# A change to a kernel

A Trainium2 kernel in raw Bass. Each change is traced through the code before it is run; then its result is given, and at the end why.

## The inputs

From the reference program:

~~~python
kernel_name = 'mk_adaln_d1_jaxref_r8_f5c877'
~~~

The reference program's inputs, by name, type and shape:

~~~text
L0_attn_x: float32 [8, 256, 128]
L0_attn_Wq: float32 [16, 128, 64]
L0_attn_Wk: float32 [16, 128, 64]
L0_attn_Wv: float32 [16, 128, 64]
L0_attn_Wp: float32 [1024, 128]
L0_attn_bp: float32 [128]
L0_attn_rel_table: float32 [33, 16]
L0_ffn_Wr: float32 [128, 8]
L0_ffn_br: float32 [8]
L0_ffn_W1: float32 [8, 128, 512]
L0_ffn_b1: float32 [8, 512]
L0_ffn_W2: float32 [8, 512, 128]
L0_ffn_b2: float32 [8, 128]
L0_ffn_gamma: float32 [128]
L0_ffn_beta: float32 [128]
L0_ffn_token_mask: int32 [4, 256]
L0_c: float32 [8, 128]
L0_wmod: float32 [128, 768]
~~~

## The kernel

This version passes the check below. Parts that the changes do not touch are left out, as marked.

~~~python
import concourse.bass as bass
from concourse import mybir
from contextlib import ExitStack
def adaln_attention_moe_kernel(nc, x, Wq, Wk, Wv, Wp, bp, rel_table, Wr, br, W1, b1, W2, b2,
                               gamma, beta, c, wmod, out):
    f32 = mybir.dt.float32
    f32r = mybir.dt.float32r
    bf16 = mybir.dt.bfloat16
    i32 = mybir.dt.int32
    ALU = mybir.AluOpType
    ACT = mybir.ActivationFunctionType
    X = mybir.AxisListType.X
    B, T, C = x.shape
    H, _, D = Wq.shape
    E, _, F = W1.shape
    P = 128
    REL = 16
    NT = B * T // P
    TPB = T // P
# ... lines 20 to 23 left out
    HG = 4
    NHG = H // HG
    GROUPS = B * NHG
    UNROLL = 2 * NHG
    FT = F // P
    EPS = 1e-5
# ... lines 30 to 34 left out
    MODS = 6
    SA, CA, GA, SB, CB, GB = range(MODS)
    ctx = ExitStack()
    with ctx:
        def sb(name, shape, dt=f32, within=ctx):
            return within.enter_context(nc.sbuf_tensor(name, shape, dt))
        def sem(name):
            return ctx.enter_context(nc.semaphore(name))
        mod_dram = nc.dram_tensor("mod_dram", [B, MODS * C], f32, kind="Internal").ap()
        band_dram = nc.dram_tensor("band_dram", [H, BAND], f32, kind="Internal").ap()
        xe_dram = nc.dram_tensor("xe_dram", [SLOTS, C], f32, kind="Internal").ap()
# ... lines 46 to 52 stand in the diff
        beta_bc = sb("beta_bc", [P, C])
        br_bc = sb("br_bc", [P, E])
# ... lines 55 to 57 left out
        stats = sb("stats", [P, NT, 6])
        mv = sb("mv", [P, NT, 2])
# ... lines 60 to 68 stand in the diff
        rv = sb("rv", [P, 12, NT])
        M1, M2, BEST, E1, W0, W1_, SL, SE, G1, G2, ONEP, SPARE = range(12)
        masks = sb("masks", [P, 2, NT, E], bf16)
# ... lines 72 to 82 left out
        HI, LO = 0, 1
        attn = ExitStack()
# ... lines 85 to 92 left out
        h2_cur = sb("h2_cur", [P, TPB, C], f32, attn)
        h2T = sb("h2T", [P, T], f32, attn)
        stats2 = sb("stats2", [P, TPB, 6], f32, attn)
# ... lines 96 to 109 stand in the diff
        pT1 = sb("pT1", [P, 2, 2, HG, P], f32r, attn)
        uT = sb("uT", [P, 2, 2, HG, T], f32r, attn)
        band = sb("band", [H, BAND], f32, attn)
# ... lines 113 to 120 stand in the diff
        w2_sb = sb("w2_sb", [P, E, FT, C])
        y_got = [sb(f"y_got{k}", [P, NT, C]) for k in range(2)]
        xe_sb = sb("xe_sb", [P, E // 2, 5, C])
        xeT = sb("xeT", [P, E // 2, 2 * CAP])
# ... lines 125 to 131 stand in the diff
        ld_w1, ld_w2 = sem("ld_w1"), sem("ld_w2")
        zero_set, zero_st = sem("zero_set"), sem("zero_st")
        id_set, id_made, band_made = sem("id_set"), sem("id_made"), sem("band_made")
        const_made = sem("const_made")
        silu_exp, silu_made = sem("silu_exp"), sem("silu_made")
        mod_ready, modrow_made, st_mod, ld_mod0, ld_modr = (
            sem(n) for n in ("mod_ready", "modrow_made", "st_mod", "ld_mod0", "ld_modr"))
        wt_ready, wt_high, wt_copied = sem("wt_ready"), sem("wt_high"), sem("wt_copied")
        stats_made, hn_chain = sem("stats_made"), sem("hn_chain")
        hr_high, hr_low, hTk_high, hTq_made = sem("hr_high"), sem("hr_low"), sem("hTk_high"), sem("hTq_made")
        k_high, t_high, u_high = sem("k_high"), sem("t_high"), sem("u_high")
        hn_made = sem("hn_made")
        hcur_made, hT_ready, hT_copied = sem("hcur_made"), sem("hT_ready"), sem("hT_copied")
        k_ready, k_copied = sem("k_ready"), sem("k_copied")
        s_ready, biased, expd, normed = sem("s_ready"), sem("biased"), sem("expd"), sem("normed")
        t_ready, t_copied = sem("t_ready"), sem("t_copied")
        u_ready, u_copied = sem("u_ready"), sem("u_copied")
        o_ready, oT_copied = sem("o_ready"), sem("oT_copied")
        oN_ready, h2_made = sem("oN_ready"), sem("h2_made")
        h2T_ready, h2T_copied = sem("h2T_ready"), sem("h2T_copied")
        lg_ready, lg_copied = sem("lg_ready"), sem("lg_copied")
# ... lines 153 to 160 stand in the diff
        masks_made, prefix_ready = sem("masks_made"), sem("prefix_ready")
        sel_made, pos_ready = sem("sel_made"), sem("pos_ready")
        idx_made, scattered = sem("idx_made"), sem("scattered")
        ld_xe = [sem(f"ld_xe{q}") for q in range(E // 2)]
        x_ready, x_copied = sem("x_ready"), sem("x_copied")
        f_ready, gelu_done = sem("f_ready"), sem("gelu_done")
        y_ready, y_copied = sem("y_ready"), sem("y_copied")
        st_y = [sem(f"st_y{r}") for r in range(2)]
        gathered = sem("gathered")
        out_made, st_out = sem("out_made"), sem("st_out")
        block = ctx.enter_context(nc.Block())
# ... lines 172 to 178 stand in the diff
            return slice(q % 2 + 8 * (q // 2 % 2), q % 2 + 8 * (q // 2 % 2) + 7, 2)
        class Links:
            def __init__(self, eng, chain, base=0, alone=False):
                self.eng, self.chain, self.count, self.alone = eng, chain, base, alone
            def __call__(self, ins):
                self.count = self.count + 1
                ins.then_inc(self.chain, 1)
                self.eng.wait_ge(self.chain, reached(self.eng, self.count) if self.alone else self.count)
        def rsqrt_steps(linked, scalar_op, tensor_op, y, a, var, out_):
            for k in range(NEWTON):
                linked(tensor_op(a, y, y, op=ALU.mult))
                linked(tensor_op(a, a, var, op=ALU.mult))
                linked(scalar_op(a, a, -0.5, 1.5, op0=ALU.mult, op1=ALU.add))
                linked(tensor_op(out_ if k == NEWTON - 1 else y, a, y, op=ALU.mult))
        wait_register = {}
        def reached(eng, value):
            if not isinstance(value, int):
                if eng not in wait_register:
                    wait_register[eng] = eng.alloc_register("reached")
                eng.reg_mov(wait_register[eng], value)
                value = wait_register[eng]
            eng.wait_ge(id_made, 1)
            return value
# ... lines 202 to 204 left out
        def w_at(at):
            return at // NHG
        def has(at, lag):
            return 0 <= at - lag < GROUPS
# ... lines 209 to 217 left out
        def _(sp):
            sp.dma_start(cT[:, :], c.rearrange("b k -> k b"), allow_slow_non_contiguous=True).then_inc(ld_c, 16)
# ... lines 220 to 238 stand in the diff
            sp.dma_start(b2_bc[:, :, :], b2.partition_broadcast(P)).then_inc(ld_small, 16)
            sp.dma_start(wr_sb[:, :], Wr).then_inc(ld_small, 16)
            sp.dma_start(b1_sb[:, :, :], b1.rearrange("e (f p) -> p e f", p=P), allow_slow_non_contiguous=True).then_inc(ld_small, 16)
            sp.wait_ge(zero_set, 1)
# ... lines 243 to 245 left out
            sp.dma_start(ye_dram[TRASH:TRASH + 1, :], zeros[0:1, 0:C]).then_inc(zero_st, 16)
            sp.wait_ge(lg_copied, B + 1)
            sp.dma_start(w1_sb[:, :, :], W1.rearrange("e c f -> c e f")).then_inc(ld_w1, 16)
            sp.dma_start(w2_sb[:, :, :, :], W2.rearrange("e (f p) c -> p e f c", p=P)).then_inc(ld_w2, 16)
            sp.wait_ge(scattered, 2 * NT * 16)
# ... lines 251 to 260 left out
            for s in range(4):
                sp.wait_ge(out_made, s + 1)
                sp.dma_start(out.rearrange("b (t p) n -> p (b t) n", p=P)[:, 4 * s:4 * s + 4, :],
                             y_got[1][:, 4 * s:4 * s + 4, :]).then_inc(st_out, 16)
            sp.wait_ge(st_out, 64)
        @block.gpsimd
        def _(pool):
            nc.gpsimd.memset(ident[:, :], 0.0).then_inc(id_set, 1)
            nc.gpsimd.memset(ones_bf[:, :], 1.0).then_inc(const_made, 1)
            pool.wait_ge(id_set, 1)
            nc.gpsimd.affine_select(out=ident[:, :], in_=ident[:, :], compare_op=ALU.not_equal,
# ... lines 272 to 277 stand in the diff
                                    ).then_inc(const_made, 1)
            nc.gpsimd.iota(slot_base[:, :, :], [[0, NT], [CAP, E]], base=-TRASH, channel_multiplier=0,
# ... lines 280 to 285 left out
            t_, s_ = nc.gpsimd.tensor_tensor, nc.gpsimd.tensor_scalar
            def input_of(b):
                links = Links(pool, hn_chain, 4 * (b - 1))
                hb, xb = hn[:, 2 * b:2 * b + TPB, :], xr[:, 2 * b:2 * b + TPB, :]
                def each(ap):
                    return ap[:, 2 * b:2 * b + TPB].unsqueeze(2).to_broadcast([P, TPB, C])
                links(t_(hb, xb, each(mv[:, :, 0]), op=ALU.subtract))
                links(t_(hb, hb, each(rstd[:, :]), op=ALU.mult))
# ... lines 294 to 315 stand in the diff
                if has(at, LAG_S):
                    n, r = m - LAG_S, at % 2
                    for k, (lo, hi) in enumerate(((0, P), (P, P + T))):
                        pool.wait_ge(inv_made, reached(pool, 2 * n + k + 1))
# ... lines 320 to 337 stand in the diff
            pool.wait_ge(zero_st, 80)
            for t in range(NT):
# ... lines 340 to 346 left out
            for t in range(NT):
                for k in range(2):
                    nc.gpsimd.indirect_dma_start(
                        out=y_got[k][:, t, :], out_offset=None, in_=ye_dram,
                        in_offset=bass.IndirectOffsetOnAxis(ap=idx[:, k, t:t + 1], axis=0),
                        bounds_check=SLOTS, oob_is_err=False
# ... lines 353 to 373 stand in the diff
                        return
                    n, r = m - LAG_S, at % 2
                    for k in ks:
# ... lines 377 to 379 left out
                        nc.scalar.activation(part, part, ACT.Exp, scale=-1.0,
                                             bias=rowmin[:, r, k:k + 1],
# ... lines 382 to 391 left out
                def u_part(k):
# ... lines 393 to 398 left out
                    nc.scalar.activation(uT[:, at % 2, HI, 2 * k:2 * k + 2, :].rearrange("p h t -> p (h t)"),
                                         banks[:, KU[k], :], ACT.Copy).then_inc(u_high, 1)
# ... lines 401 to 408 left out
                if has(at, 0):
                    for k in range(2):
                        act.wait_ge(k_ready, 2 * m + k + 1)
                        if at >= 2:
                            act.wait_ge(s_ready, 3 * (m - 2) + 3)
# ... lines 414 to 420 stand in the diff
            attention(act, step)
            act.wait_ge(top_made, 1)
            nc.scalar.activation(rv[:, E1, :], rv[:, SPARE, :], ACT.Exp).then_inc(e1_made, 1)
            for e in range(E):
                for f in range(FT):
# ... lines 426 to 428 left out
                    nc.scalar.activation(gT[:, e % 2, f, :], banks[:, 2 + f, 0:CAP], ACT.Gelu,
                                         bias=b1_sb[:, e, f:f + 1]).then_inc(gelu_done, 1)
        @block.tensor
        def _(pe):
# ... lines 433 to 435 left out
            def weights(q):
                for g in range(4):
                    out_ = banks[:, 4 + q % 4, g * P:(g + 1) * P]
                    if q < 6:
                        gg = 4 * (q % 2) + g
                        last = tr(out_, wqkv[:, q // 2, 2 * gg:2 * gg + 2, :].rearrange("p h d -> p (h d)"),
                                  ident[:, :])
                        continue
# ... lines 444 to 452 stand in the diff
            pe.wait_ge(ld_mod, 16)
            for k, (lo, hi) in enumerate(((0, 512), (512, MODS * C))):
                mm(banks[0:B, k, 0:hi - lo], silu[:, 1, :], wmod_sb[:, lo:hi],
                   start=True, stop=True).then_inc(mod_ready, 1)
            pe.wait_ge(ld_w, 32)
# ... lines 458 to 467 stand in the diff
                return mm(out_, l(LO), r(HI), start=False, stop=stop)
            def step(m, at, w):
                def scores(k):
                    if not has(at, LAG_S):
                        return
                    n, r, par = m - LAG_S, at % 2, (at - LAG_S) // NHG % 2
                    if k == 0:
                        pe.wait_ge(k_copied, 2 * n + 2)
                        if (at - LAG_S) % NHG == 0:
                            pe.wait_ge(hTq_made, 2 * w + 2)
# ... lines 478 to 484 left out
                def transposed(k):
# ... lines 486 to 492 left out
                    for q in range(4):
                        if k < 2:
                            h, t = 2 * k + q // 2, q % 2
                            src = S2[:, r, h, 0:P] if t == 0 else S2[:, r, h, P:2 * P]
                        else:
                            src = S2[:, r, q, 2 * P:3 * P]
                        last = tr(banks[:, TP[(3 * (at - LAG_T) + k) % 2], q * P:(q + 1) * P], src, ident[:, :])
                    last.then_inc(t_ready, 1)
                def weighted(k):
                    if not has(at, LAG_U):
# ... lines 503 to 508 stand in the diff
                    else:
                        pe.wait_ge(u_copied, 2 * (m - 5) + k + 1)
                    mm3(banks[:, KU[k], :], lambda a: h_r[:, par, a, 0, :],
                        lambda a: pT0[:, r, a, 2 * k:2 * k + 2, :], True, False)
# ... lines 513 to 536 stand in the diff
                                  ident[:, :])
# ... lines 538 to 543 stand in the diff
                    for j in range(HG):
                        last = mm3(banks[:, OB, 0:T], lambda a: G_r[:, a, HG * g + j, :],
# ... lines 546 to 559 stand in the diff
                        elif at >= 1:
                            pe.wait_ge(k_copied, 2 * (m - 1) + k + 1)
                        for j in range(2):
                            last = mm3(banks[:, KU[k], j * T:(j + 1) * T],
# ... lines 564 to 576 stand in the diff
                mm(banks[:, 0, 0:3 * E], ones_bf[:, :], cnt_bf[:, :, :].rearrange("p a e -> p (a e)"),
                   start=True, stop=True).then_inc(count_ready, 1)
            def prefix(bank, mask):
                out_ = banks[:, bank, 0:NT * E].rearrange("p (t e) -> p t e", e=E)
# ... lines 581 to 630 left out
        def _(dve):
            v = nc.vector
            link = Links(dve, dve_chain)
            def rsqrt(linked, out_, var, n):
                y, a = nwt[:, 1, 0:n], nwt[:, 2, 0:n]
                linked(v.tensor_scalar(nwt[:, 0, 0:n], var, EPS, None, op0=ALU.add))
                linked(v.tensor_scalar(a.bitcast(i32), nwt[:, 0, 0:n].bitcast(i32), 1, None,
                                       op0=ALU.logical_shift_right))
# ... lines 639 to 645 stand in the diff
            v.tensor_tensor(silu[:, 1, :], cT[:, :], silu[:, 2, :], op=ALU.mult).then_inc(silu_made, 1)
# ... lines 647 to 658 left out
            far = T - REL - 1
# ... lines 660 to 674 stand in the diff
                v.scalar_tensor_tensor(half[:, LO, heads_of(q - 6), :],
                                       banks[:, 4 + q % 4, :].rearrange("p (g n) -> p g n", g=4),
                                       SCALE if q < 10 else 1.0,
                                       half[:, HI, heads_of(q - 6), :].bitcast(f32),
                                       op0=ALU.mult, op1=ALU.subtract).then_inc(wt_copied, 1)
            dve.wait_ge(ld_mod0, 16)
            for t in range(TPB):
                last = v.tensor_scalar(hn[:, t, :], xr[:, t, :], mv[:, t, 0:1], rstd_all[:, t:t + 1],
# ... lines 683 to 716 stand in the diff
                        return
                    n, r, g = m - LAG_S, at % 2, (at - LAG_S) % NHG
                    if at - LAG_S >= 2 and k == 0:
                        dve.wait_ge(t_ready, 3 * (m - 4) + 3)
                    bank = SP_[(3 * at + k) % 2]
                    dve.wait_ge(s_ready, reached(dve, 3 * n + k + 1))
                    if k == 0:
                        parts = [(banks[:, bank, h * P:(h + 1) * P], S2[:, r, h, 0:P],
                                  bias_sb[:, HG * g + h, P:T], h) for h in range(HG)]
                    else:
                        parts = [(banks[:, bank, (h % 2) * T:(h % 2 + 1) * T], S2[:, r, h, P:P + T],
                                  bias_sb[:, HG * g + h, :], HG + h) for h in (2 * k - 2, 2 * k - 1)]
                    for src, dst, row, col in parts:
                        v.tensor_tensor_reduce(out=dst, in0=src, in1=row, scale=-1.0, scalar=3e38,
                                               op0=ALU.add, op1=ALU.min,
                                               accum_out=rowmin[:, r, col:col + 1]).then_inc(biased, 1)
                def low(dst, src, high):
                    return v.tensor_tensor(dst, src, high.bitcast(f32), op=ALU.subtract)
# ... lines 735 to 741 left out
                def u_low(k):
                    if not has(at, LAG_U):
                        return
                    dve.wait_ge(u_high, 2 * (m - LAG_U) + k + 1)
                    part = [uT[:, at % 2, a, 2 * k:2 * k + 2, :].rearrange("p h t -> p (h t)") for a in (HI, LO)]
                    low(part[LO], banks[:, KU[k], :], part[HI]).then_inc(u_copied, 1)
                def inverse(k):
                    if not has(at, LAG_S):
                        return
# ... lines 751 to 792 stand in the diff
                    v.tensor_tensor(gtmp[:, 0, :, :],
# ... lines 794 to 816 stand in the diff
            dve.wait_ge(const_made, 8)
            def r(k):
                return rt[:, k, :, :]
# ... lines 820 to 823 left out
            def best(src, m_, oh):
                link(v.tensor_reduce(tok(m_), src, axis=X, op=ALU.max))
                link(v.tensor_tensor(r(SCORE), src, tok_e(m_), op=ALU.is_equal))
# ... lines 827 to 834 stand in the diff
            link(v.tensor_scalar(tok(ONEP), tok(E1), 1.0, None, op0=ALU.add))
# ... lines 836 to 962 left out
~~~

## The check

Each version is built for the chip and then run in the instruction-level simulator with its race detector on. The run must end, and the outputs must be finite and agree with the reference within bounds. A version can fail by a data race, a semaphore race, a deadlock, NaN or inf, wrong values, a read of memory that it has not written, or a refusal by the build. The simulator fills memory that was never written with NaN and refuses most reads of bytes that still belong to an earlier tile.

## Change 1, to the kernel above

~~~diff
--- before.py
+++ after.py
@@ -46,7 +46,7 @@
         ye_dram = nc.dram_tensor("ye_dram", [SLOTS + 1, C], f32, kind="Internal").ap()
         ident = sb("ident", [P, P])
         xr = sb("xr", [P, NT, C])
-        hn = sb("hn", [P, NT, C])
+        hn = sb("hn", [P, NT + TPB, C])
         mod = sb("mod", [P, B, MODS, C])
         bp_bc = sb("bp_bc", [P, C])
         gamma_bc = sb("gamma_bc", [P, C])
@@ -60,9 +60,9 @@
         rstd = sb("rstd", [P, NT])
         rstd_all = sb("rstd_all", [P, NT])
         NEWTON = 3
-        LN2_POOL_LINKS = 1 + 4 * NEWTON + 3
+        LN2_POOL_LINKS = 2
         nwt = sb("nwt", [P, 3, NT])
-        lg = sb("lg", [P, NT, E])
+        lg = sb("lg", [P, TPB + NT, E])
         zeros = sb("zeros", [P, 640])
         rt = sb("rt", [P, 12, NT, E])
         LG2, OH1, OH2, SCORE, KEY, SEL, SLOT, MASKED, PREF, EQF, TMP, LOWFIRST = range(12)
@@ -96,14 +96,18 @@
         mv2 = sb("mv2", [P, TPB, 2], f32, attn)
         nw2 = sb("nw2", [P, 4, TPB], f32, attn)
         gtmp = sb("gtmp", [P, 2, TPB, C], f32, attn)
+        h_cur = sb("h_cur", [P, TPB, C], f32, attn)
+        hTk = sb("hTk", [P, 2, 2, T], f32r, attn)
         start = ExitStack()
         wqkv = sb("wqkv", [P, 3, H, D], f32, start)
+        wqT = sb("wqT", [P, H // 2, C], f32, start)
+        wkT = sb("wkT", [P, H // 2, C], f32, start)
+        wmod_sb = sb("wmod_sb", [P, MODS * C], f32, start)
+        modrow = sb("modrow", [B, MODS, C], f32, start)
+        wvT = sb("wvT", [P, H // 2, C], f32, start)
         wp_sb = sb("wp_sb", [P, H // 2, C], f32, start)
-        wT = sb("wT", [P, 3, H // 2, C], f32, start)
         start.close()
-        h_cur = sb("h_cur", [P, TPB, C], f32, attn)
         h_r = sb("h_r", [P, 2, 2, TPB, C], f32r, attn)
-        hTk = sb("hTk", [P, 2, 2, T], f32r, attn)
         hTq = sb("hTq", [P, 2, 2, T], f32r, attn)
         kT = sb("kT", [P, 2, 2, HG, T], f32r, attn)
         pT0 = sb("pT0", [P, 2, 2, HG, T], f32r, attn)
@@ -113,8 +117,6 @@
         tabT = sb("tabT", [H, 2 * REL + 1], f32, attn)
         cT = sb("cT", [P, B], f32, attn)
         silu = sb("silu", [P, 3, B], f32, attn)
-        wmod_sb = sb("wmod_sb", [P, MODS * C], f32, attn)
-        modrow = sb("modrow", [B, MODS, C], f32, attn)
         gsign = sb("gsign", [B, 2, C], f32, attn)
         attn.close()
         w1_sb = sb("w1_sb", [P, E, F])
@@ -125,7 +127,8 @@
         gT = sb("gT", [P, 2, FT, CAP])
         y_sb = sb("y_sb", [P, 2, 3, C])
         banks = ctx.enter_context(nc.psum_tensor("banks", [P, 8, 512], f32))
-        KU, SP_, TP, OB, AUX = (0, 1), (2, 3), (4, 5), 6, 7
+        KU, SP_, TP, OB, AUX, HT0 = (0, 1), (2, 3), (4, 5), 6, 7, 2
+        ld_x0 = sem("ld_x0")
         ld_x, ld_w, ld_wp, ld_c, ld_mod, ld_tab, ld_small, ld_bias, st_band = (
             sem(n) for n in ("ld_x", "ld_w", "ld_wp", "ld_c", "ld_mod", "ld_tab", "ld_small",
                              "ld_bias", "st_band"))
@@ -153,8 +156,8 @@
         inv_made = sem("inv_made")
         dve_chain = sem("dve_chain")
         ln2_pool, ln2_dve = sem("ln2_pool"), sem("ln2_dve")
-        attn_made, x2_made, guess_made, h2_kept = (
-            sem("attn_made"), sem("x2_made"), sem("guess_made"), sem("h2_kept"))
+        attn_made, x2_made, norm2_made, h2_kept = (
+            sem("attn_made"), sem("x2_made"), sem("norm2_made"), sem("h2_kept"))
         pool_chain = sem("pool_chain")
         top_made, e1_made = sem("top_made"), sem("e1_made")
         search_chain, counted, count_ready = sem("search_chain"), sem("counted"), sem("count_ready")
@@ -172,7 +175,8 @@
         def both(ap):
             return ap.unsqueeze(1).to_broadcast([P, TPB, C])
         LAG_S, LAG_T, LAG_U, LAG_O = 2, 3, 4, 5
-        STEPS = GROUPS + 2 * NHG
+        G_IN_STEP = ((10, 11), (12, 13))
+        STEPS = GROUPS + 2 * NHG + 1
         def flip(ap):
             return ap.rearrange("p (t n) -> p t n", n=P)[:, :, ::-1]
         def heads_of(q):
@@ -220,19 +224,21 @@
             sp.dma_start(wmod_sb[:, :], wmod).then_inc(ld_mod, 16)
             sp.dma_start(wqkv[:, 0, :, :], Wq.rearrange("h c d -> c h d")).then_inc(ld_w, 16)
             sp.dma_start(wqkv[:, 1, :, :], Wk.rearrange("h c d -> c h d")).then_inc(ld_w, 16)
+            x_tiles = x.rearrange("b (t p) n -> p (b t) n", p=P)
+            sp.dma_start(xr[:, TPB:, :], x_tiles[:, TPB:, :]).then_inc(ld_x, 16)
             sp.dma_start(wqkv[:, 2, :, :], Wv.rearrange("h c d -> c h d")).then_inc(ld_wp, 16)
             sp.dma_start(wp_sb[:, :, :], Wp.rearrange("(g p) n -> p g n", p=P)).then_inc(ld_wp, 16)
             sp.wait_ge(modrow_made, 1)
             sp.dma_start(mod_dram, modrow[:, :, :].rearrange("b a n -> b (a n)")).then_inc(st_mod, 16)
             sp.wait_ge(st_mod, 16)
-            sp.dma_start(mod[:, 0, :, :].rearrange("p a n -> p (a n)"), mod_dram[0, :].partition_broadcast(P)
+            sp.dma_start(mod[:, 0:2, :, :].rearrange("p b a n -> p b (a n)"), mod_dram[0:2, :].partition_broadcast(P)
                          ).then_inc(ld_mod0, 16)
             sp.wait_ge(band_made, 1)
             sp.dma_start(band_dram, band[:, :]).then_inc(st_band, 16)
             sp.wait_ge(st_band, 16)
             sp.dma_start(bias_sb[:, :, :], bass.AP(band_dram.tensor, 0, [[1, P], [BAND, H], [1, T]])
                          ).then_inc(ld_bias, 16)
-            sp.dma_start(mod[:, 1:, :, :].rearrange("p b a n -> p b (a n)"), mod_dram[1:, :].partition_broadcast(P)
+            sp.dma_start(mod[:, 2:, :, :].rearrange("p b a n -> p b (a n)"), mod_dram[2:, :].partition_broadcast(P)
                          ).then_inc(ld_modr, 16)
             for dst, src in ((gamma_bc, gamma), (beta_bc, beta), (br_bc, br)):
                 sp.dma_start(dst[:, :], src.partition_broadcast(P)).then_inc(ld_small, 16)
@@ -272,6 +278,7 @@
                                     fill=1.0, base=0, pattern=[[-1, P]], channel_multiplier=1
                                     ).then_inc(id_made, 1)
             nc.gpsimd.memset(zeros[:, :], 0.0).then_inc(zero_set, 1)
+            nc.gpsimd.memset(h2_cur[:, :, :], 0.0).then_inc(h2_made, 1)
             pool.wait_ge(const_made, 1)
             nc.gpsimd.affine_select(out=before_bf[:, :], in_=ones_bf[:, :], compare_op=ALU.is_gt,
                                     fill=0.0, base=0, pattern=[[1, P]], channel_multiplier=-1
@@ -294,22 +301,18 @@
                 links(t_(hb, hb, both(mod[:, b, CA, :]), op=ALU.mult))
                 links(t_(hb, hb, both(mod[:, b, SA, :]), op=ALU.add))
             def step(m, at, w):
-                if at % NHG == 0 and has(at, 0):
-                    pool.wait_ge(hT_copied, reached(pool, w + 1))
-                    if w_at(at) >= 2:
-                        pool.wait_ge(s_ready, reached(pool, 3 * (m - 5) + 3))
-                    for k in (HI, LO):
-                        nc.gpsimd.tensor_copy(hTq[:, w_at(at) % 2, k, :].rearrange("p (t n) -> p t n", n=P),
-                                              flip(hTk[:, w_at(at) % 2, k, :].bitcast(f32))).then_inc(hTq_made, 1)
                 if at == 0:
                     pool.wait_ge(stats_made, 1)
+                    pool.wait_ge(ld_mod0, 16)
+                if at == 1:
                     pool.wait_ge(ld_modr, 16)
                 b = w - 2
-                if at % NHG == 2 and w_at(at) >= 2:
-                    links = Links(pool, ln2_pool, LN2_POOL_LINKS * b, alone=True)
+                late = w_at(at) >= 2
+                links = Links(pool, ln2_pool, LN2_POOL_LINKS * b, alone=True)
+                def mods(k):
+                    return mod[:, bass.ds(b, 1), k, :].to_broadcast([P, TPB, C])
+                if at % NHG == 2 and late:
                     xb = xr[:, bass.ds(2 * b, TPB), :]
-                    def mods(k):
-                        return mod[:, bass.ds(b, 1), k, :].to_broadcast([P, TPB, C])
                     pool.wait_ge(attn_made, reached(pool, b + 1))
                     links(t_(gtmp[:, 1, :, :], gtmp[:, 0, :, :], mods(GA), op=ALU.mult))
                     t_(xb, xb, gtmp[:, 1, :, :], op=ALU.add).then_inc(x2_made, 1)
@@ -320,18 +323,24 @@
                         part = S2[:, r, :, lo:hi]
                         t_(part, part, rowinv[:, r, HG * k:HG * k + HG].unsqueeze(2)
                            .to_broadcast([P, HG, hi - lo]), op=ALU.mult).then_inc(normed, 1)
+                if at % NHG == 0 and has(at, 0):
+                    pool.wait_ge(hT_copied, reached(pool, w + 1))
+                    if w_at(at) >= 2:
+                        pool.wait_ge(s_ready, reached(pool, 3 * (m - 5) + 3))
+                    for k in (HI, LO):
+                        nc.gpsimd.tensor_copy(hTq[:, w_at(at) % 2, k, :].rearrange("p (t n) -> p t n", n=P),
+                                              flip(hTk[:, w_at(at) % 2, k, :].bitcast(f32))).then_inc(hTq_made, 1)
                 if at < B - 1:
                     input_of(at + 1)
-                if at % NHG == 2 and w_at(at) >= 2:
-                    pool.wait_ge(guess_made, reached(pool, b + 1))
-                    rsqrt_steps(links, s_, t_, nw2[:, 1, :], nw2[:, 2, :], nw2[:, 3, :], nw2[:, 1, :])
-                    links(t_(gtmp[:, 0, :, :], xb, mv2[:, :, 0].unsqueeze(2).to_broadcast([P, TPB, C]),
-                             op=ALU.subtract))
-                    links(t_(gtmp[:, 1, :, :], gtmp[:, 0, :, :],
-                             nw2[:, 1, :].unsqueeze(2).to_broadcast([P, TPB, C]), op=ALU.mult))
-                    links(t_(gtmp[:, 0, :, :], gtmp[:, 1, :, :], mods(CB), op=ALU.mult))
-                    t_(h2_cur[:, :, :], gtmp[:, 0, :, :], mods(SB), op=ALU.add).then_inc(h2_made, 1)
-                    pool.wait_ge(h2_made, reached(pool, b + 1))
+                if at == B - 1:
+                    nc.gpsimd.memset(hn[:, NT:, :], 0.0).then_inc(hn_chain, 4)
+                if at % NHG == 3 and late:
+                    links.count = LN2_POOL_LINKS * b + 1
+                    pool.wait_ge(h2T_ready, reached(pool, w - 1))
+                    pool.wait_ge(norm2_made, reached(pool, b + 1))
+                    links(t_(gtmp[:, 1, :, :], gtmp[:, 0, :, :], mods(CB), op=ALU.mult))
+                    t_(h2_cur[:, :, :], gtmp[:, 1, :, :], mods(SB), op=ALU.add).then_inc(h2_made, 1)
+                    pool.wait_ge(h2_made, reached(pool, b + 2))
                     nc.gpsimd.tensor_copy(hn[:, bass.ds(2 * b, TPB), :], h2_cur[:, :, :]).then_inc(h2_kept, 1)
             attention(pool, step)
             pool.wait_ge(idx_made, 1)
@@ -353,21 +362,23 @@
                     ).then_inc(gathered, 16)
         @block.scalar
         def _(act):
-            act.dma_start(xr[:, :, :], x.rearrange("b (t p) n -> p (b t) n", p=P)).then_inc(ld_x, 16)
+            act.dma_start(xr[:, 0:TPB, :], x[0].rearrange("(t p) n -> p t n", p=P)).then_inc(ld_x0, 16)
             act.dma_start(tabT[:, :], rel_table.rearrange("r h -> h r"), allow_slow_non_contiguous=True).then_inc(ld_tab, 16)
             act.dma_start(bp_bc[:, :], bp.partition_broadcast(P)).then_inc(ld_tab, 16)
             act.wait_ge(ld_c, 16)
             nc.scalar.activation(silu[:, 0, :], cT[:, :], ACT.Exp, scale=-1.0).then_inc(silu_exp, 1)
-            for q in range(6 + 8):
+            def weights_out(q):
                 act.wait_ge(wt_ready, q + 1)
                 src = banks[:, 4 + q % 4, :]
                 if q < 6:
-                    dst = wT[:, q // 2, 4 * (q % 2):4 * (q % 2) + 4, :].rearrange("p g n -> p (g n)")
+                    dst = (wqT, wkT, wvT)[q // 2][:, 4 * (q % 2):4 * (q % 2) + 4, :].rearrange("p g n -> p (g n)")
                     nc.scalar.activation(dst, src, ACT.Copy).then_inc(wt_copied, 1)
                 else:
                     dst = (A_r, G_r)[(q - 6) // 4][:, HI, heads_of(q - 6), :]
                     nc.scalar.activation(dst, src.rearrange("p (g n) -> p g n", g=4), ACT.Copy,
                                          scale=SCALE if q < 10 else 1.0).then_inc(wt_high, 1)
+            for q in range(10):
+                weights_out(q)
             def step(m, at, w):
                 def exps(ks):
                     if not has(at, LAG_S):
@@ -414,7 +425,10 @@
                         nc.scalar.activation(
                             kT[:, at % 2, HI, 2 * k:2 * k + 2, :].rearrange("p h t -> p (h t)"),
                             banks[:, KU[k], :], ACT.Copy).then_inc(k_high, 1)
-                if at % NHG == 0 and w_at(at) >= 2:
+                if at < 2:
+                    for q in G_IN_STEP[at]:
+                        weights_out(q)
+                if at % NHG == 0 and 2 <= w_at(at) < B + 2:
                     act.wait_ge(o_ready, m - 4)
                     nc.scalar.activation(oT[:, :].rearrange("p (t n) -> p t n", n=P),
                                          flip(banks[:, OB, 0:T]), ACT.Copy).then_inc(oT_copied, 1)
@@ -444,9 +458,9 @@
                     h = range(H)[heads_of(q - 6)][g]
                     lo = D * (h % 2)
                     if q < 10:
-                        l, r = wT[lo:lo + D, 1, h // 2, :], wT[lo:lo + D, 0, h // 2, :]
+                        l, r = wkT[lo:lo + D, h // 2, :], wqT[lo:lo + D, h // 2, :]
                     else:
-                        l, r = wT[lo:lo + D, 2, h // 2, :], wp_sb[lo:lo + D, h // 2, :]
+                        l, r = wvT[lo:lo + D, h // 2, :], wp_sb[lo:lo + D, h // 2, :]
                     last = mm(out_, l, r, start=True, stop=True)
                 last.then_inc(wt_ready, 1)
             pe.wait_ge(silu_made, 1)
@@ -458,10 +472,13 @@
             for q in (0, 1, 2, 3):
                 weights(q)
             pe.wait_ge(ld_wp, 32)
-            for q in range(4, 14):
+            for q in range(4, 10):
                 pe.wait_ge(wt_copied, max(q - 3, 6 if q >= 6 else 0))
                 weights(q)
-            pe.wait_ge(wt_copied, 14)
+            pe.wait_ge(hcur_made, 1)
+            for t in range(TPB):
+                last = tr(banks[:, HT0, t * P:(t + 1) * P], h_cur[:, t, :], ident[:, :])
+            last.then_inc(hT_ready, 1)
             def mm3(out_, l, r, start, stop):
                 mm(out_, l(HI), r(HI), start=start, stop=False)
                 mm(out_, l(HI), r(LO), start=False, stop=False)
@@ -503,6 +520,8 @@
                         return
                     n, r, par = m - LAG_U, at % 2, (at - LAG_U) // NHG % 2
                     if k == 0:
+                        if (at - LAG_U) % NHG == 0:
+                            pe.wait_ge(hr_low, w)
                         pe.wait_ge(t_copied, 3 * n + 3)
                     if has(at, 1):
                         pe.wait_ge(k_copied, 2 * (m - 1) + k + 1)
@@ -513,24 +532,24 @@
                     mm3(banks[:, KU[k], :].rearrange("p (h t) -> p h t", h=2)[:, :, P:T],
                         lambda a: h_r[:, par, a, 1, :],
                         lambda a: pT1[:, r, a, 2 * k:2 * k + 2, :], False, True).then_inc(u_ready, 1)
+                if at == 2 * NHG - 1:
+                    pe.wait_ge(ld_small, 16 * 6)
                 scores(0)
-                if at % NHG == 0 and has(at, 0):
-                    pe.wait_ge(hcur_made, w + 1)
-                    if w_at(at) >= 2:
-                        pe.wait_ge(lg_copied, w - 1)
-                    for t in range(TPB):
-                        last = tr(banks[:, AUX, t * P:(t + 1) * P], h_cur[:, t, :], ident[:, :])
-                    last.then_inc(hT_ready, 1)
                 scores(1)
                 weighted(0)
                 transposed(0)
                 scores(2)
                 weighted(1)
                 transposed(1)
+                if at % NHG == 0 and w_at(at) >= 2:
+                    pe.wait_ge(h2_made, w - 1)
+                    if w_at(at) < B:
+                        pe.wait_ge(hT_copied, w + 1)
+                    for t in range(TPB):
+                        last = tr(banks[:, AUX, t * P:(t + 1) * P], h2_cur[:, t, :], ident[:, :])
+                    last.then_inc(h2T_ready, 1)
                 if at % NHG == 1 and w_at(at) >= 2:
                     pe.wait_ge(oT_copied, w - 1)
-                    if w_at(at) < B:
-                        pe.wait_ge(hT_copied, w + 1)
                     pe.wait_ge(lg_copied, w - 1)
                     for t in range(TPB):
                         last = tr(banks[:, AUX, T + t * P:T + (t + 1) * P], oT[:, t * P:(t + 1) * P],
@@ -538,6 +557,8 @@
                     last.then_inc(oN_ready, 1)
                 if has(at, LAG_O):
                     n, r, g = m - LAG_O, (at - LAG_O) % 2, (at - LAG_O) % NHG
+                    if at == LAG_O:
+                        pe.wait_ge(wt_copied, 14)
                     pe.wait_ge(u_copied, 2 * n + 2)
                     if g == 0 and w_at(at) >= 2:
                         pe.wait_ge(oT_copied, w - 1)
@@ -546,14 +567,19 @@
                                    lambda a: uT[:, r, a, j, :], g == 0 and j == 0, g == NHG - 1 and j == HG - 1)
                     last.then_inc(o_ready, 1)
                 transposed(2)
-                if at % NHG == 3 and w_at(at) >= 2:
-                    pe.wait_ge(h2_made, w - 1)
+                if at % NHG == 2 and w_at(at) < B:
+                    pe.wait_ge(hcur_made, w + 2)
+                    pe.wait_ge(hT_copied, w + 1)
+                    if w_at(at) >= 2:
+                        pe.wait_ge(attn_made, w - 1)
                     for t in range(TPB):
-                        last = tr(banks[:, AUX, t * P:(t + 1) * P], h2_cur[:, t, :], ident[:, :])
-                    last.then_inc(h2T_ready, 1)
+                        last = tr(banks[:, AUX, t * P:(t + 1) * P], h_cur[:, t, :], ident[:, :])
+                    last.then_inc(hT_ready, 1)
                 if has(at, 0):
                     if at % NHG == 0:
                         pe.wait_ge(hT_copied, w + 1)
+                    if at == 0:
+                        pe.wait_ge(wt_copied, 10)
                     for k in range(2):
                         if has(at, LAG_U):
                             pe.wait_ge(u_copied, 2 * (m - LAG_U) + k + 1)
@@ -564,13 +590,16 @@
                                        lambda a: A_r[:, a, HG * (at % NHG) + 2 * k + j, :],
                                        lambda a: hTk[:, w_at(at) % 2, a, :], True, True)
                         last.then_inc(k_ready, 1)
-                if at % NHG == 3 and w_at(at) >= 2:
+                if at < 2:
+                    for q in G_IN_STEP[at]:
+                        pe.wait_ge(wt_copied, q - 3)
+                        weights(q)
+                if at % NHG == 0 and w_at(at) >= 2:
                     pe.wait_ge(h2T_copied, w - 1)
                     for t in range(TPB):
                         last = mm(banks[:, AUX, T + t * E:T + (t + 1) * E], h2T[:, t * P:(t + 1) * P],
                                   wr_sb[:, :], start=True, stop=True)
                     last.then_inc(lg_ready, 1)
-            pe.wait_ge(ld_small, 16 * 6)
             attention(pe, step)
             with pe.Fori(0, ROUNDS) as i:
                 pe.wait_ge(counted, i + 1)
@@ -639,7 +668,6 @@
                 linked(v.tensor_scalar(y.bitcast(i32), a.bitcast(i32), -1.0, float(0x5f3759df),
                                        op0=ALU.mult, op1=ALU.add))
                 rsqrt_steps(linked, v.tensor_scalar, v.tensor_tensor, y, a, nwt[:, 0, 0:n], out_)
-            v.memset(nwt[:, 0, 0:1], 0.0).then_inc(lg_copied, 1)
             dve.wait_ge(silu_exp, 1)
             link(v.tensor_scalar(silu[:, 1, :], silu[:, 0, :], 1.0, None, op0=ALU.add))
             link(v.reciprocal(silu[:, 2, :], silu[:, 1, :]))
@@ -660,15 +688,16 @@
             link(v.memset(band[:, far:], NEG))
             link(v.tensor_copy(band[:, 0:far], tabT[:, 0:1].to_broadcast([H, far])))
             v.tensor_copy(band[:, far:far + REL + 1], tabT[:, 0:REL + 1]).then_inc(band_made, 1)
-            dve.wait_ge(ld_x, 16)
-            for t in range(NT):
-                last = v.bn_stats(stats[:, t, :], xr[:, t, :])
-            link(last)
-            for t in range(NT):
-                last = v.bn_aggr(mv[:, t, :], stats[:, t, :])
-            link(last)
-            rsqrt(link, rstd_all[:, :], mv[:, :, 1], NT)
-            v.tensor_copy(rstd[:, :], rstd_all[:, :]).then_inc(stats_made, 1)
+            def statistics(lo, hi, out_):
+                for t in range(lo, hi):
+                    last = v.bn_stats(stats[:, t, :], xr[:, t, :])
+                link(last)
+                for t in range(lo, hi):
+                    last = v.bn_aggr(mv[:, t, :], stats[:, t, :])
+                link(last)
+                rsqrt(link, out_, mv[:, lo:hi, 1], hi - lo)
+            dve.wait_ge(ld_x0, 16)
+            statistics(0, TPB, rstd_all[:, 0:TPB])
             def weight_low(q):
                 dve.wait_ge(wt_high, q - 5)
                 half = (A_r, G_r)[(q - 6) // 4]
@@ -683,34 +712,54 @@
                                        op0=ALU.subtract, op1=ALU.mult)
             link(last)
             link(v.tensor_tensor(hn[:, 0:TPB, :], hn[:, 0:TPB, :], both(mod[:, 0, CA, :]), op=ALU.mult))
-            link(v.tensor_tensor(hn[:, 0:TPB, :], hn[:, 0:TPB, :], both(mod[:, 0, SA, :]), op=ALU.add))
-            for q in range(6, 14):
+            v.tensor_tensor(h_cur[:, :, :], hn[:, 0:TPB, :], both(mod[:, 0, SA, :]), op=ALU.add
+                            ).then_inc(hcur_made, 1)
+            dve.wait_ge(ld_x, 16)
+            statistics(TPB, NT, rstd_all[:, TPB:])
+            v.tensor_copy(rstd[:, TPB:], rstd_all[:, TPB:]).then_inc(stats_made, 1)
+            for q in range(6, 10):
                 weight_low(q)
-            def ln2_part(k, at, w):
-                if at % NHG != 2 or w_at(at) < 2:
+            dve.wait_ge(hT_ready, 1)
+            v.tensor_copy(hTk[:, 0, HI, :], banks[:, HT0, 0:T]).then_inc(hTk_high, 1)
+            dve.wait_ge(hTk_high, 1)
+            v.tensor_tensor(hTk[:, 0, LO, :], banks[:, HT0, 0:T], hTk[:, 0, HI, :].bitcast(f32),
+                            op=ALU.subtract).then_inc(hT_copied, 1)
+            def ln2_ops(b):
+                mean, var, a, z = mv2[:, :, 0], nw2[:, 3, :], nw2[:, 2, :], nw2[:, 1, :]
+                stt = v.scalar_tensor_tensor
+                yield lambda: [v.bn_stats(stats2[:, t, :], xr[:, bass.ds(2 * b + t, 1), :]) for t in range(TPB)]
+                yield lambda: [v.bn_aggr(mv2[:, t, :], stats2[:, t, :]) for t in range(TPB)]
+                yield lambda: [v.tensor_scalar(var, mv2[:, :, 1], EPS, None, op0=ALU.add)]
+                yield lambda: [v.tensor_scalar(a.bitcast(i32), var.bitcast(i32), 1, None,
+                                               op0=ALU.logical_shift_right)]
+                yield lambda: [v.tensor_scalar(z.bitcast(i32), a.bitcast(i32), -1.0, float(0x5f3759df),
+                                               op0=ALU.mult, op1=ALU.add)]
+                for k in range(NEWTON):
+                    yield lambda k=k: [stt(a, z, 0.25 ** k, z, op0=ALU.mult, op1=ALU.mult)]
+                    yield lambda: [v.tensor_tensor(a, a, var, op=ALU.mult)]
+                    yield lambda: [stt(z, a, -3.0, z, op0=ALU.add, op1=ALU.mult)]
+                yield lambda: [v.tensor_scalar(z, z, (-0.5) ** NEWTON, None, op0=ALU.mult)]
+                yield lambda: [v.tensor_scalar(gtmp[:, 0, t, :], xr[:, bass.ds(2 * b + t, 1), :],
+                                               mv2[:, t, 0:1], nw2[:, 1, t:t + 1],
+                                               op0=ALU.subtract, op1=ALU.mult) for t in range(TPB)]
+            LN2_OPS = 7 + 3 * NEWTON
+            ln2_left = {}
+            def ln2(at, w, count=1):
+                if at % NHG < 2 or w_at(at) < 2:
                     return
-                b = w - 2
-                if k == 0:
-                    dve.wait_ge(x2_made, reached(dve, b + 1))
-                    for t in range(TPB):
-                        last = v.bn_stats(stats2[:, t, :], xr[:, bass.ds(2 * b + t, 1), :])
-                    last.then_inc(ln2_dve, 1)
-                elif k == 1:
-                    dve.wait_ge(ln2_dve, reached(dve, 4 * b + 1))
-                    for t in range(TPB):
-                        last = v.bn_aggr(mv2[:, t, :], stats2[:, t, :])
-                    last.then_inc(ln2_dve, 1)
-                elif k == 2:
-                    dve.wait_ge(ln2_dve, 4 * b + 2)
-                    v.tensor_scalar(nw2[:, 3, :], mv2[:, :, 1], EPS, None, op0=ALU.add).then_inc(ln2_dve, 1)
-                elif k == 3:
-                    dve.wait_ge(ln2_dve, 4 * b + 3)
-                    v.tensor_scalar(nw2[:, 2, :].bitcast(i32), nw2[:, 3, :].bitcast(i32), 1, None,
-                                    op0=ALU.logical_shift_right).then_inc(ln2_dve, 1)
-                elif k == 4:
-                    dve.wait_ge(ln2_dve, 4 * b + 4)
-                    v.tensor_scalar(nw2[:, 1, :].bitcast(i32), nw2[:, 2, :].bitcast(i32), -1.0,
-                                    float(0x5f3759df), op0=ALU.mult, op1=ALU.add).then_inc(guess_made, 1)
+                b, key = w - 2, at // NHG
+                if key not in ln2_left:
+                    ln2_left[key] = list(ln2_ops(b))
+                for _ in range(count):
+                    done = LN2_OPS - len(ln2_left[key])
+                    if done == LN2_OPS:
+                        return
+                    if done == 0:
+                        dve.wait_ge(x2_made, reached(dve, b + 1))
+                    else:
+                        dve.wait_ge(ln2_dve, reached(dve, (LN2_OPS - 1) * b + done))
+                    last = ln2_left[key].pop(0)()[-1]
+                    last.then_inc(norm2_made if done == LN2_OPS - 1 else ln2_dve, 1)
             def step(m, at, w):
                 def bias(k):
                     if not has(at, LAG_S):
@@ -751,42 +800,42 @@
                     n, r, part = m - LAG_S, at % 2, slice(HG * k, HG * k + HG)
                     dve.wait_ge(expd, 2 * HG * n + HG * (k + 1))
                     v.reciprocal(rowinv[:, r, part], rowsum[:, r, part]).then_inc(inv_made, 1)
-                new = at % NHG == 0 and has(at, 0)
+                new = at % NHG == 2 and w_at(at) < B
+                par = (w_at(at) + 1) % 2
                 if new:
-                    if w_at(at) >= 1:
-                        dve.wait_ge(hn_chain, 4 * w)
-                        dve.wait_ge(hT_ready, w)
+                    dve.wait_ge(hn_chain, 4 * (w + 1))
+                    dve.wait_ge(hT_ready, w + 1)
+                    dve.wait_ge(hr_low, w + 1)
+                    v.tensor_copy(h_cur[:, :, :], hn[:, bass.ds(2 * (w + 1), TPB), :]).then_inc(hcur_made, 1)
+                if at == LAG_S:
+                    dve.wait_ge(ld_bias, 16)
+                if at == 2 * NHG - 1:
+                    dve.wait_ge(ld_small, 16 * 6)
+                bias(0)
+                bias(1)
+                ln2(at, w)
+                if at % NHG == 1 and has(at, 0):
                     if w_at(at) >= 2:
-                        dve.wait_ge(u_ready, 2 * (m - 5) + 2)
-                    src = hn[:, bass.ds(2 * w, TPB), :]
-                    par = w_at(at) % 2
-                    v.tensor_copy(h_cur[:, :, :], src).then_inc(hcur_made, 1)
-                    v.tensor_copy(h_r[:, par, HI, :, :], src).then_inc(hr_high, 1)
-                bias(0)
-                if new:
+                        dve.wait_ge(u_ready, 2 * (m - 6) + 2)
+                    v.tensor_copy(h_r[:, w_at(at) % 2, HI, :, :], h_cur[:, :, :]).then_inc(hr_high, 1)
+                bias(2)
+                ln2(at, w)
+                if at % NHG == 1 and has(at, 0):
                     dve.wait_ge(hr_high, w + 1)
-                    low(h_r[:, par, LO, :, :], h_cur[:, :, :], h_r[:, par, HI, :, :]).then_inc(hr_low, 1)
-                bias(1)
-                if new:
-                    dve.wait_ge(hT_ready, w + 1)
-                    if w_at(at) >= 2:
-                        dve.wait_ge(hTq_made, 2 * w - 2)
-                        dve.wait_ge(k_ready, 2 * (m - 5) + 2)
-                    v.tensor_copy(hTk[:, par, HI, :], banks[:, AUX, 0:T]).then_inc(hTk_high, 1)
-                bias(2)
+                    low(h_r[:, w_at(at) % 2, LO, :, :], h_cur[:, :, :], h_r[:, w_at(at) % 2, HI, :, :]
+                        ).then_inc(hr_low, 1)
                 u_low(0)
-                if new:
-                    dve.wait_ge(hTk_high, w + 1)
-                    low(hTk[:, par, LO, :], banks[:, AUX, 0:T], hTk[:, par, HI, :]).then_inc(hT_copied, 1)
-                ln2_part(0, at, w)
+                ln2(at, w)
                 t_low(0)
-                ln2_part(1, at, w)
-                ln2_part(2, at, w)
+                ln2(at, w)
                 inverse(0)
-                ln2_part(3, at, w)
                 u_low(1)
-                ln2_part(4, at, w)
+                ln2(at, w)
                 t_low(1)
+                if at % NHG == 0 and w_at(at) >= 2:
+                    dve.wait_ge(h2T_ready, w - 1)
+                    v.tensor_copy(h2T[:, :], banks[:, AUX, 0:T]).then_inc(h2T_copied, 1)
+                ln2(at, w)
                 inverse(1)
                 if at % NHG == 1 and w_at(at) >= 2:
                     dve.wait_ge(oN_ready, w - 1)
@@ -794,23 +843,33 @@
                                     banks[:, AUX, T:2 * T].rearrange("p (t n) -> p t n", t=TPB),
                                     both(bp_bc[:, :]), op=ALU.add).then_inc(attn_made, 1)
                 t_low(2)
-                if at % NHG == 3 and w_at(at) >= 2:
-                    dve.wait_ge(h2T_ready, w - 1)
-                    v.tensor_copy(h2T[:, :], banks[:, AUX, 0:T]).then_inc(h2T_copied, 1)
+                ln2(at, w)
+                if new:
+                    dve.wait_ge(hT_ready, w + 2)
+                    if w_at(at) >= 1:
+                        dve.wait_ge(hTq_made, 2 * w)
+                        dve.wait_ge(k_ready, 2 * (m - 3) + 2)
+                    v.tensor_copy(hTk[:, par, HI, :], banks[:, AUX, 0:T]).then_inc(hTk_high, 1)
                 if has(at, 0):
                     for k in range(2):
                         dve.wait_ge(k_high, 2 * m + k + 1)
                         part = [kT[:, at % 2, a, 2 * k:2 * k + 2, :].rearrange("p h t -> p (h t)")
                                 for a in (HI, LO)]
                         low(part[LO], banks[:, KU[k], :], part[HI]).then_inc(k_copied, 1)
-                if at % NHG == 3 and w_at(at) >= 2:
+                        ln2(at, w)
+                ln2(at, w, LN2_OPS if at % NHG == 3 else 1)
+                if new:
+                    dve.wait_ge(hTk_high, w + 2)
+                    low(hTk[:, par, LO, :], banks[:, AUX, 0:T], hTk[:, par, HI, :]).then_inc(hT_copied, 1)
+                if at < 2:
+                    for q in G_IN_STEP[at]:
+                        weight_low(q)
+                if at % NHG == 0 and w_at(at) >= 2:
                     dve.wait_ge(lg_ready, w - 1)
                     v.tensor_tensor(lg[:, bass.ds(2 * (w - 2), TPB), :],
                                     banks[:, AUX, T:T + TPB * E].rearrange("p (t e) -> p t e", t=TPB),
                                     br_bc[:, :].unsqueeze(1).to_broadcast([P, TPB, E]),
                                     op=ALU.add).then_inc(lg_copied, 1)
-            dve.wait_ge(ld_bias, 16)
-            dve.wait_ge(ld_small, 16 * 6)
             attention(dve, step)
             dve.wait_ge(lg_copied, B + 1)
             dve.wait_ge(h2_kept, B)
@@ -827,8 +886,8 @@
                 link(v.tensor_tensor(r(TMP), r(SCORE), r(LOWFIRST), op=ALU.mult))
                 link(v.tensor_reduce(tok(BEST), r(TMP), axis=X, op=ALU.max))
                 link(v.tensor_tensor(r(oh), r(TMP), tok_e(BEST), op=ALU.is_equal))
-            best(lg[:, :, :], M1, OH1)
-            link(v.scalar_tensor_tensor(r(LG2), r(OH1), -3e38, lg[:, :, :], op0=ALU.mult, op1=ALU.add))
+            best(lg[:, TPB:, :], M1, OH1)
+            link(v.scalar_tensor_tensor(r(LG2), r(OH1), -3e38, lg[:, TPB:, :], op0=ALU.mult, op1=ALU.add))
             best(r(LG2), M2, OH2)
             v.tensor_tensor(tok(SPARE), tok(M2), tok(M1), op=ALU.subtract).then_inc(top_made, 1)
             dve.wait_ge(e1_made, 1)
~~~

### Trace

1. The hunks in order.
- `hn` gains TPB slots and `lg` TPB leading slots; `LN2_POOL_LINKS` becomes 2.
- `h_cur` and `hTk` move out of the start overlay. `wT` splits in three, and `wmod_sb` and `modrow` enter the overlay.
- `HT0`=bank 2 and `ld_x0` are new, `norm2_made` replaces `guess_made`, and STEPS gains one.
- SP: x is split, and mod loads as 0:2 and 2:.
- Pool: `h2_cur` memset, later `hTq`, `hn` padding with an increment of 4, and LN2 cut over two steps.
- ACT: weights 10 to 13 go into steps 0 and 1, and `oT` is bounded by B+2.
- PE: early transpose of batch 0, h2 transpose and logits at step 4w, `h_cur` transpose at 4w+2.
- DVE: split statistics, sixteen `ln2_ops`, moved `h_r`/`hTk`/`h2T`/`lg` work, and `lg[:, TPB:]` in the selection.

2. Sizes: `x` is [8, 256, 128], so C=128. `heads_of` reaches 16 heads, so NHG=4. `B - 1` inputs are made in the prologue steps; B=8 agrees with eight slots of T=256 and is used as the example. GROUPS=32 and STEPS=41, steps 0 to 40. The body of `attention` is left out.

3. Does the overlay destroy weights still needed?
- Bytes from its start: wqkv 0–12288, wqT to 16384, wkT to 20480, wmod to 23552, modrow to 26624, wvT to 30720, wp to 34816.
- Overlaid: h_r 0–4096, hTq to 8192, kT to 24576, pT0 to 40960.
- kT is first written after `k_ready` of step 0, and PE waited `wt_copied` 10 first, so wqT and wkT are done. kT[1] LO touches 1024 bytes of modrow. The DVE passed `ld_mod0`, which follows `st_mod`, so that read is over.
- wvT and wp sit under pT0. pT0 is first written at step 3, from transposes that PE issues after q=13 of step 1. h_r at step 1 and hTq at step 0 follow `hT_ready` 1, issued after every wqkv transpose.

4. Startup wait cycle?
- PE for q=4 to 9 needs at most `wt_copied` 6, which ACT gives alone. Then PE waits `hcur_made` 1.
- The DVE reaches that after `ld_x0` and `ld_mod0`, with no wait on PE weights. It then does q=6..9 and `hT_ready` 1. HT0 is bank 2, while weights use 4 to 7. Scores reuse bank 2 at step 2, after `hTq_made`, which follows `hT_copied`. No cycle appears.

5. Delayed G weights: q=10, 11, 12, 13 use banks 6, 7, 4, 5 and wait `wt_copied` 7, 8, 9, 10, the exact copies of q=6..9. Bank 7 is reused at step 2 after `hcur_made` 2, later in DVE order than `weight_low(11)`. Banks 4 and 5 wait on `normed`, behind step 2's `inv_made`. Bank 6 has `wt_copied` 14. All three uses are ordered.

6. `h_cur` handoff.
- At step 4w+2 the DVE waits `hn_chain` 4(w+1), `hT_ready` w+1 and `hr_low` w+1. For w=0: 4, 1, 1, all met. For w=3: 16, 4, 4. For w=7: 32, 8, 8.
- `input_of(1..7)` gives 28 and the padding memset adds 4, making 32. The slot read is 16:18, which that memset wrote.
- The read of `h_cur` at 4w+5 on the same DVE is covered by `hT_ready` w+2, since PE waited `hcur_made` w+2.
- Is an increment of 4 on a memset legal? The Trainium skill lists compute semaphores as incremented by 1. No printed line shows the builder refusing another amount, so a doubt remains.

7. `h_r` reuse: at 4w+1 the DVE waits `u_ready` 2(4w-5)+2, the last u of batch w-2. PE at 4w+4 waits `hr_low` equal to the older batch plus one. `hTk` parity (w+1)%2 is guarded by `k_ready` 2(4w-1)+2 and `hTq_made` 2w, which cover all of batch w-1.

8. Bank 7 (the skill wants a semaphore guard per PSUM bank and quadrant).
- Step 8: h2 transpose waits `h2_made` 1 (the memset) and `hT_copied` 3. The DVE copies `h2T`, PE waits `h2T_copied` 1 for logits, and `lg_copied` 1 follows.
- Step 9: oN waits `lg_copied` 1. Step 10: the h_cur transpose waits `attn_made` 1 and `hT_copied` 3.
- Is step 32 open, where w=8 drops the `hT_copied` wait? PE at step 31 waits `u_copied` from the DVE's step 31, which is after step 30's `hT_copied` 9. This closes it.
- Step 36 waits `h2_made` 8, whose pool chain includes `attn_made` 7. Step 40 needs 9 and 8 likewise.

9. Counts at the end: `lg_copied` rises for w=2..10, nine times, equal to B+1. Batch b lands at `lg` slot 2(b+1), so `lg[:, TPB:]` is right. `oT_copied` rises for w=2..9. The dummy first row uses zeroed `h2_cur`. `ld_small` 96 was waited at step 7 on PE and DVE.

10. LN2 chain.
- There are 5+9+1+1=16 yields, equal to 7+3·3. Fifteen increment `ln2_dve`, matching base 15b; each op waits for its predecessor.
- The algebra: z becomes -2y1, 4y2, -8y3; factors 1, 1/4, 1/16 restore y², and (-0.5)³ restores y3.
- Steps 38 and 39 take the sixteen ops, the last call draining the rest. The pool restarts at 2b+1 and reaches 2b+2.
- `gtmp` 0: the pool's mod product reads it after `norm2_made`. The next DVE overwrite waits `oN_ready`, which passes `lg_copied` and `h2_made` b+2. `h2_cur` is rewritten only after `h2T_ready` w-1.

11. Operand shapes: the last LN2 op writes `gtmp[:, 0, t, :]`, [P,128], from `xr[:, bass.ds(2 * b + t, 1), :]`, [P,1,128]. The element counts agree; `bn_stats` accepts that view as input, but an elementwise shape check is another matter. The printed lines do not decide it.

12. Pool and inputs: `input_of(1)` at step 0 needs mod[1], inside `ld_mod0`; `input_of(2)` waits `ld_modr`. `rstd[:, TPB:]` suffices because b starts at 1. The pool's x2 work at 4w+2 needs `attn_made` from 4w+1, so the DVE's `x2_made` wait has no cycle. At 4w+3 the pool does `normed` before `norm2_made`.

13. Tail overlay: SP's w1 load still waits `lg_copied` B+1, whose chain covers PE, the DVE and the pool up to `h2_made`. The pool's closing copy from `h2_cur` is not in that chain; before the change it was not either, and neither `h2_cur`'s offset nor the w1/w2 ranges move. The omitted offsets decide whether they overlap. Outside the attention region, `hn` and `lg` grow by about 1 KiB.

14. Forecast: no certain fault appears. The riskiest new access is PE's write of bank 7 at step 32 without `hT_copied`, closed by the `u_copied` wait in step 31. The remaining doubts are build rules: the increment of 4 and the singleton-dimension operand. A pass is expected.

Verdict before the run: it passes the check (chance of passing: 73 in 100).

### Result

The version passed the check.

## Why change 1 passed

A near version failed with a data race:

~~~text
RaceCondition: Single-core race (core 0)
WRITE(kT) without proper synchronization with prior op READ(wp_sb) which is PE instruction #57, but this WRITE is only synchronized with PE instructions through #50.
Prior Instruction I-1876 :  PE Matmult wait:S[wt_copied]>=7 out=[dt.float32@banks_set+3072:[[4096, 128], [1, 128]]] in=[dt.float32@wp_sb_set:[[1024, 64], [1, 128]], dt.float32@wT_set+2048:[[3072, 64], [1, 128]]] start_tensor_calc=True stop_tensor_calc=True tile_size=(64, 128) tile_position=(0, 0) 
[cut]
~~~

From that version to this one:

~~~diff
--- before.py
+++ after.py
@@ -101,6 +101,10 @@
         start = ExitStack()
         wqkv = sb("wqkv", [P, 3, H, D], f32, start)
+        wqT = sb("wqT", [P, H // 2, C], f32, start)
+        wkT = sb("wkT", [P, H // 2, C], f32, start)
+        wmod_sb = sb("wmod_sb", [P, MODS * C], f32, start)
+        modrow = sb("modrow", [B, MODS, C], f32, start)
+        wvT = sb("wvT", [P, H // 2, C], f32, start)
         wp_sb = sb("wp_sb", [P, H // 2, C], f32, start)
-        wT = sb("wT", [P, 3, H // 2, C], f32, start)
         start.close()
         h_r = sb("h_r", [P, 2, 2, TPB, C], f32r, attn)
@@ -114,6 +118,4 @@
         cT = sb("cT", [P, B], f32, attn)
         silu = sb("silu", [P, 3, B], f32, attn)
-        wmod_sb = sb("wmod_sb", [P, MODS * C], f32, attn)
-        modrow = sb("modrow", [B, MODS, C], f32, attn)
         gsign = sb("gsign", [B, 2, C], f32, attn)
         attn.close()
@@ -370,5 +372,5 @@
                 src = banks[:, 4 + q % 4, :]
                 if q < 6:
-                    dst = wT[:, q // 2, 4 * (q % 2):4 * (q % 2) + 4, :].rearrange("p g n -> p (g n)")
+                    dst = (wqT, wkT, wvT)[q // 2][:, 4 * (q % 2):4 * (q % 2) + 4, :].rearrange("p g n -> p (g n)")
                     nc.scalar.activation(dst, src, ACT.Copy).then_inc(wt_copied, 1)
                 else:
@@ -457,7 +459,7 @@
                     lo = D * (h % 2)
                     if q < 10:
-                        l, r = wT[lo:lo + D, 1, h // 2, :], wT[lo:lo + D, 0, h // 2, :]
+                        l, r = wkT[lo:lo + D, h // 2, :], wqT[lo:lo + D, h // 2, :]
                     else:
-                        l, r = wT[lo:lo + D, 2, h // 2, :], wp_sb[lo:lo + D, h // 2, :]
+                        l, r = wvT[lo:lo + D, h // 2, :], wp_sb[lo:lo + D, h // 2, :]
                     last = mm(out_, l, r, start=True, stop=True)
                 last.then_inc(wt_ready, 1)
~~~

The riskiest move is deferring G weights q=10 to 13 into steps 0 and 1, because their operands share bytes with attention buffers.

From the overlay start, `h_r` takes 0–4096, `hTq` reaches 8192, `kT` 24576 and `pT0` 40960. In the near version `wp_sb` stood right after `wqkv`, at 12288–16384. That is the range of `kT[0]` LO, written in step 0, when q=10 may still be reading. The message shows this: a matmul with `S[wt_copied]>=7` writes `banks_set+3072` (bank 6, q=10) and reads `wp_sb`. The `kT` write was ordered only through PE #50, not #57. The exact write is not printed; the LO subtraction is likely.

This version places `wqT`, `wkT`, `wmod_sb` and `modrow` first, which puts `wvT` at 26624–30720 and `wp_sb` at 30720–34816, past `kT`. Both lie under `pT0`, first written from step 3 transposes that PE issues after q=13. The `wqT` and `wkT` reads end before `k_ready`.

In the older passing kernel `pe.wait_ge(wt_copied, 14)` stood before attention and covered every weight read.

The deciding rule comes from the message: a write must be synchronized with earlier reads of the same bytes.

On a chip. No chip run of this version is shown, and a pass in the simulator leaves that open.

The trace in hindsight. Step 3 decided it: it laid out the overlay in bytes and put `wvT` and `wp_sb` under `pT0`, behind q=13. Recounting gives the same offsets.

Step 13 is false in "neither `h2_cur`'s offset nor the w1/w2 ranges move": `hn`, allocated earlier, grows by 2·128·4 = 1024 bytes and `lg` grows too, so all of them shift, by the same amount. Their relative overlap is unchanged.

The pass settles, for build and simulator, the increment of 4 on the memset (step 6) and the [P,1,128] operand (step 11). Steps 2 and 13 rested on left-out lines, the body of `attention` and the omitted offsets.

To carry over. When matmuls are deferred past the start of a phase whose buffers reuse their operands' bytes, add up the overlay offsets and check, for each operand, that each engine's first overwriting write waits, directly or through another engine, on an increment carried by the last reading matmul or by a matmul or transpose that PE issues after it.
